# Host-side split of the image into column-parity planes, one DMA per image and per output half, and clipped row ranges in the first convolution's matmuls

A Trainium2 kernel in raw Bass, reviewed for correctness before it was run.

## The reference

~~~python
import numpy as np
import jax
import jax.numpy as jnp
def _softmax(x, axis=-1):
    return jax.nn.softmax(x, axis=axis)
def _gelu(x):
    return jax.nn.gelu(x, approximate=True)
def _silu(x):
    return jax.nn.silu(x)
def _sigmoid(x):
    return jax.nn.sigmoid(x)
def _layernorm(x, axis=-1, eps=1e-05):
    m = jnp.mean(x, axis=axis, keepdims=True)
    v = jnp.var(x, axis=axis, keepdims=True)
    return (x - m) / jnp.sqrt(v + eps)
def _scatter_add(tgt, idx, src, axis=0):
    return tgt.at[idx].add(src)
def _segment_sum(src, seg, n):
    return jax.ops.segment_sum(src, seg, n)
kernel_name = 'mk_conv_seq_d1_conv_nchw256_r4_f70084'
def setup_inputs(seed: int=0):
    np.random.seed(seed)
    _w = jnp.asarray
    def _rec_inputs():
        import jax
        import jax.numpy as jnp
        _gk = jax.random.key(seed)
        x = -0.0002091 + 1 * jax.random.normal(jax.random.fold_in(_gk, 1), (32, 64, 56, 56), jnp.float32)
        return x
    x = _rec_inputs()
    def _L0_conv_setup():
        import jax, jax.numpy as jnp
        import numpy as np
        EPS = 1e-05
        def _conv3x3(x, w, stride=1):
            return jax.lax.conv_general_dilated(x, w, window_strides=(stride, stride), padding=((1, 1), (1, 1)), dimension_numbers=('NCHW', 'OIHW', 'NCHW'))
        def _bn(x, gamma, beta, mean, var):
            inv = gamma * jax.lax.rsqrt(var + EPS)
            return x * inv[None, :, None, None] + (beta - mean * inv)[None, :, None, None]
        key = jax.random.key(seed)
        ks = jax.random.split(key, 11)
        N, C, H, W = (32, 64, 56, 56)
        x = jax.random.normal(ks[0], (N, C, H, W), dtype=jnp.float32)
        fan = C * 9
        w1 = jax.random.normal(ks[1], (C, C, 3, 3), dtype=jnp.float32) / np.sqrt(fan)
        w2 = jax.random.normal(ks[2], (C, C, 3, 3), dtype=jnp.float32) / np.sqrt(fan)
        g1 = jax.random.uniform(ks[3], (C,), dtype=jnp.float32, minval=0.5, maxval=1.5)
        b1 = jax.random.normal(ks[4], (C,), dtype=jnp.float32) * 0.1
        m1 = jax.random.normal(ks[5], (C,), dtype=jnp.float32) * 0.1
        v1 = jax.random.uniform(ks[6], (C,), dtype=jnp.float32, minval=0.5, maxval=1.5)
        g2 = jax.random.uniform(ks[7], (C,), dtype=jnp.float32, minval=0.5, maxval=1.5)
        b2 = jax.random.normal(ks[8], (C,), dtype=jnp.float32) * 0.1
        m2 = jax.random.normal(ks[9], (C,), dtype=jnp.float32) * 0.1
        v2 = jax.random.uniform(ks[10], (C,), dtype=jnp.float32, minval=0.5, maxval=1.5)
        return {'x': x, 'w1': w1, 'g1': g1, 'b1': b1, 'm1': m1, 'v1': v1, 'w2': w2, 'g2': g2, 'b2': b2, 'm2': m2, 'v2': v2}
    _L0_conv_all = _L0_conv_setup()
    _L0_conv_in = {k: v for k, v in _L0_conv_all.items() if k in ('w1', 'g1', 'b1', 'm1', 'v1', 'w2', 'g2', 'b2', 'm2', 'v2')}
    del _L0_conv_all
    return {'x': x, 'L0_conv_w1': _L0_conv_in['w1'], 'L0_conv_g1': _L0_conv_in['g1'], 'L0_conv_b1': _L0_conv_in['b1'], 'L0_conv_m1': _L0_conv_in['m1'], 'L0_conv_v1': _L0_conv_in['v1'], 'L0_conv_w2': _L0_conv_in['w2'], 'L0_conv_g2': _L0_conv_in['g2'], 'L0_conv_b2': _L0_conv_in['b2'], 'L0_conv_m2': _L0_conv_in['m2'], 'L0_conv_v2': _L0_conv_in['v2']}
def reference(x, L0_conv_w1, L0_conv_g1, L0_conv_b1, L0_conv_m1, L0_conv_v1, L0_conv_w2, L0_conv_g2, L0_conv_b2, L0_conv_m2, L0_conv_v2):
    import jax
    import jax.numpy as jnp
    def _L0_conv_ref(x, w1, g1, b1, m1, v1, w2, g2, b2, m2, v2):
        import jax, jax.numpy as jnp
        import numpy as np
        EPS = 1e-05
        def _conv3x3(x, w, stride=1):
            return jax.lax.conv_general_dilated(x, w, window_strides=(stride, stride), padding=((1, 1), (1, 1)), dimension_numbers=('NCHW', 'OIHW', 'NCHW'))
        def _bn(x, gamma, beta, mean, var):
            inv = gamma * jax.lax.rsqrt(var + EPS)
            return x * inv[None, :, None, None] + (beta - mean * inv)[None, :, None, None]
        identity = x
        out = jax.nn.relu(_bn(_conv3x3(x, w1, stride=1), g1, b1, m1, v1))
        out = _bn(_conv3x3(out, w2, stride=1), g2, b2, m2, v2)
        return jax.nn.relu(out + identity)
    def _gn(v, G=32, eps=1e-05):
        B_, C_, H_, W_ = v.shape
        g = v.reshape(B_, G, C_ // G, H_, W_)
        m = jnp.mean(g, axis=(2, 3, 4), keepdims=True)
        s = jnp.var(g, axis=(2, 3, 4), keepdims=True)
        return ((g - m) / jnp.sqrt(s + eps)).reshape(v.shape)
    def _ln_c(v, eps=1e-06):
        m = jnp.mean(v, axis=1, keepdims=True)
        s = jnp.var(v, axis=1, keepdims=True)
        return (v - m) / jnp.sqrt(s + eps)
    def _ln_t(v, eps=1e-05):
        m = jnp.mean(v, axis=-1, keepdims=True)
        s = jnp.var(v, axis=-1, keepdims=True)
        return (v - m) / jnp.sqrt(s + eps)
    def _to_tokens(v):
        B_, C_, H_, W_ = v.shape
        return v.reshape(B_, C_, H_ * W_).transpose(0, 2, 1)
    def _from_tokens(t, like):
        B_, C_, H_, W_ = like.shape
        return t.transpose(0, 2, 1).reshape(B_, C_, H_, W_)
    x = _L0_conv_ref(x, L0_conv_w1, L0_conv_g1, L0_conv_b1, L0_conv_m1, L0_conv_v1, L0_conv_w2, L0_conv_g2, L0_conv_b2, L0_conv_m2, L0_conv_v2)
    return x
_drawn_inputs = setup_inputs
def setup_inputs(seed=0):
    import zlib
    import numpy as np
    out = dict(_drawn_inputs(seed))
    spreads = {}
    factors = {}
    for name, (base, spread) in spreads.items():
        noise = np.random.default_rng([zlib.crc32(name.encode()), seed]).standard_normal(out[name].shape)
        drawn = base * np.exp(spread * noise) if base else spread * noise
        out[name] = jnp.asarray(drawn.astype(out[name].dtype))
    for name, factor in factors.items():
        out[name] = (out[name] * factor).astype(out[name].dtype)
    return out
~~~

## The kernel before

This version passed the check below.

~~~python
from contextlib import ExitStack
import concourse.bass as bass
from concourse import mybir
F32 = mybir.dt.float32
F32R = mybir.dt.float32r
ALU = mybir.AluOpType
ACT = mybir.ActivationFunctionType
EPS = 1e-5
XBUFS = 2
TBUFS = 4
OUTER = {1: {0: 0, 3: 1}, 2: {3: 0, 0: 1}}
WARM_UP = 5
EVEN, ODD, SUM_T1, SUM_T2 = range(4)
def residual_block(nc, x, w1, w2, params, out):
    N, C, H, W = x.shape
    P = 2 * C
    NQ = H // 2
    NP = NQ + 1
    WQ = W // 2
    assert P == 128 and N % 4 == 0
    HALF1 = ((0, (NP + 1) // 2), ((NP + 1) // 2, NP))
    HALF2 = ((0, NQ // 2), (NQ // 2, NQ))
    MAXN = HALF1[0][1] * WQ
    HPLANE = NP * (WQ + 1) + 1
    with ExitStack() as ctx:
        def sb(name, shape, dt=F32):
            return ctx.enter_context(nc.sbuf_tensor(name, shape, dt))
        def sem(name):
            return ctx.enter_context(nc.semaphore(name))
        x_sb = sb("x_sb", [P, XBUFS, NQ, W + 2])
        x_outer = sb("x_outer", [P, 2, NQ, WQ])
        x_inner = sb("x_inner", [P, TBUFS, 2, NQ, WQ])
        x_hi = sb("x_hi", [P, 2, 4, NQ + 2, WQ], F32R)
        x_lo = sb("x_lo", [P, 2, 4, NQ + 2, WQ], F32R)
        hidden = sb("hidden", [P, 2 * (HPLANE + 1)])
        t_inner = sb("t_inner", [P, 2, NP, WQ])
        t_outer = sb("t_outer", [P, 2, NP, WQ])
        t1_hi = sb("t1_hi", [P, NP, WQ], F32R)
        t1_lo = sb("t1_lo", [P, NP, WQ], F32R)
        h_hi = sb("h_hi", [P, 2, 2, NP, WQ], F32R)
        h_lo = sb("h_lo", [P, 2, 2, NP, WQ], F32R)
        z = sb("z", [P, 2, 2, MAXN])
        out_sb = sb("out_sb", [P, 2, NQ // 2, W])
        w_raw = {1: sb("w1_raw", [P, 3, 3, C]), 2: sb("w2_raw", [P, 3, 3, C])}
        bn = sb("bn", [P, 8 + 4 * C])
        var = sb("var", [P, 2 + 2 * C])
        inv = sb("inv", [P, 2 + 2 * C])
        tmp = sb("tmp", [P, 2 + 2 * C])
        bias = sb("bias", [P, 2])
        g_t = {1: sb("g1_t", [P, 4, 3, C]), 2: sb("g2_t", [P, 4, 3, C])}
        g_sum = {1: sb("g1_sum", [P, 3, C]), 2: sb("g2_sum", [P, 3, C])}
        wmat = {1: sb("w1_mat", [P, 4, 2, P]), 2: sb("w2_mat", [P, 4, 2, P])}
        w_hi = {1: sb("w1_hi", [P, 4, 2, P], F32R), 2: sb("w2_hi", [P, 4, 2, P], F32R)}
        w_lo = {1: sb("w1_lo", [P, 4, 2, P], F32R), 2: sb("w2_lo", [P, 4, 2, P], F32R)}
        psum = ctx.enter_context(nc.psum_tensor("psum", [P, 2, 4, 512], F32))
        x_in = [sem(f"x_in{i}") for i in range(XBUFS)]
        w_in = {1: sem("w1_in"), 2: sem("w2_in")}
        bn_in = sem("bn_in")
        x_zeroed = sem("x_zeroed")
        mat_zeroed = sem("mat_zeroed")
        zeroed = sem("zeroed")
        bits_set = sem("bits_set")
        var_ready = sem("var_ready")
        std_ready = sem("std_ready")
        inv_ready = sem("inv_ready")
        bn_step = {1: sem("bn_step1"), 2: sem("bn_step2")}
        scale_ready = {1: sem("scale1_ready"), 2: sem("scale2_ready")}
        bias_ready = sem("bias_ready")
        prep = {1: sem("prep1"), 2: sem("prep2")}
        outer_taps = {1: sem("outer_taps1"), 2: sem("outer_taps2")}
        sets = ("inner1", "outer1", "all2")
        mat_filled, mat_ready, whi_ready, wlo_ready = (
            {which: sem(f"{what}_{which}") for which in sets} for what in ("filled", "mat", "whi", "wlo"))
        tx_ready = {"inner": sem("tx_inner"), "outer": sem("tx_outer")}
        xhi_ready = {"inner": sem("xhi_inner"), "outer": sem("xhi_outer")}
        xlo_ready = {"inner": sem("xlo_inner"), "outer": sem("xlo_outer")}
        th_ready = {"t1": sem("th_t1"), "t2": sem("th_t2"), "outer": sem("th_outer")}
        hhi_ready = {"t1": sem("hhi_t1"), "outer": sem("hhi_outer")}
        hlo_ready = {"t1": sem("hlo_t1"), "outer": sem("hlo_outer")}
        inner = {1: sem("inner1"), 2: sem("inner2")}
        z_ready = {1: sem("z1_ready"), 2: sem("z2_ready")}
        res_ready = sem("res_ready")
        joined = {1: sem("joined1"), 2: sem("joined2")}
        outer = {1: sem("outer1"), 2: sem("outer2")}
        hidden_ready = sem("hidden_ready")
        out_ready = sem("out_ready")
        stored = [sem("stored_a"), sem("stored_b")]
        x_rows = x.rearrange("n c (j p) w -> n p c j w", p=2)
        out_rows = out.rearrange("n c (j p) w -> n p c j w", p=2)
        hid_data = hidden[:, 0:2 * (HPLANE + 1)].rearrange("p (s r) -> p s r", s=2)[:, :, 0:NP * (WQ + 1)] \
            .rearrange("p s (r c) -> p s r c", c=WQ + 1)
        hid_cols = hidden[:, 0:2 * HPLANE].rearrange("p (s r) -> p s r", s=2)[:, :, 0:NP * (WQ + 1)] \
            .rearrange("p s (r c) -> p s r c", c=WQ + 1)
        def wait(eng, semaphore, value):
            if isinstance(value, int) and value <= 0:
                return
            eng.wait_ge(semaphore, value)
        def run(eng, step):
            for s in (-1, 0, 1):
                step(s, s % 4)
            with eng.Fori(0, (N - 4) // 4) as turn:
                for k in range(4):
                    step(turn * 4 + (2 + k), (2 + k) % 4)
            for s in range(N - 2, N + 2):
                step(s, s % 4)
        def is_step(s, number):
            return isinstance(s, int) and s == number
        def there_is(s, image):
            return not isinstance(s, int) or 0 <= image < N
        X_BLOCKS = ((0, 0, 1, 0), (0, 1, 0, 0), (0, 1, 1, 1), (1, 0, 0, 1), (1, 0, 1, 2), (1, 1, 0, 2))
        HID_BLOCKS = ((0, 0, 0, 1), (0, 0, 1, 0), (0, 1, 0, 0), (1, 0, 1, 2), (1, 1, 0, 2), (1, 1, 1, 1))
        FILTERS = {"inner1": (1, slice(1, 3)), "outer1": (1, slice(0, 4, 3)), "all2": (2, slice(0, 4))}
        def chain(eng, semaphore):
            done = [0]
            def after(ins):
                done[0] += 1
                ins.then_inc(semaphore, 1)
                eng.wait_ge(semaphore, done[0])
            return after
        def double_inner_filters(eng, conv, after):
            w, g, total = w_raw[conv], g_t[conv], g_sum[conv]
            after(eng.tensor_tensor(total[:], w[:, :, 0, :], w[:, :, 2, :], ALU.add))
            eng.tensor_tensor(g[:, 1], total[:], w[:, :, 1, :], ALU.add)
            after(eng.tensor_tensor(g[:, 2], total[:], w[:, :, 1, :], ALU.subtract))
        def double_outer_filters(conv):
            nc.scalar.wait_ge(w_in[conv], 16)
            nc.scalar.activation(g_t[conv][:, 0], w_raw[conv][:, :, 0, :], ACT.Copy, scale=2.0)
            nc.scalar.activation(g_t[conv][:, 3], w_raw[conv][:, :, 2, :], ACT.Copy,
                                 scale=-2.0).then_inc(outer_taps[conv], 1)
        def fill_matrix(copy, which, blocks):
            conv, filters = FILTERS[which]
            for far, ki, mo, kh in blocks:
                half = slice(ki * C, ki * C + C)
                ins = copy(wmat[conv][half, filters, far, mo * C:mo * C + C], g_t[conv][half, filters, kh, :])
            ins.then_inc(mat_filled[which], 1)
        def scale_matrix(eng, which):
            conv, filters = FILTERS[which]
            eng.wait_ge(mat_filled[which], 1)
            eng.wait_ge(scale_ready[conv], 1)
            part = wmat[conv][:, filters].rearrange("p i f (s c) -> p i (f s) c", c=C)
            row = inv[:, 2 + (conv - 1) * C:2 + conv * C]
            scale = row.unsqueeze(1).unsqueeze(1).broadcast_to((P, part.shape[1], 4, C))
            eng.tensor_tensor(part, part, scale, ALU.mult).then_inc(mat_ready[which], 1)
        def high_weights(which):
            conv, part = FILTERS[which]
            nc.scalar.wait_ge(mat_ready[which], 1)
            nc.scalar.activation(w_hi[conv][:, part], wmat[conv][:, part], ACT.Copy).then_inc(whi_ready[which], 1)
        def low_weights(eng, which):
            conv, part = FILTERS[which]
            eng.wait_ge(whi_ready[which], 1)
            eng.tensor_tensor(w_lo[conv][:, part], wmat[conv][:, part], w_hi[conv][:, part].bitcast(F32),
                              ALU.subtract).then_inc(wlo_ready[which], 1)
        def newton_step(eng, after, part):
            after(eng.tensor_tensor(tmp[:, part], inv[:, part], inv[:, part], ALU.mult))
            after(eng.tensor_tensor(tmp[:, part], tmp[:, part], var[:, part], ALU.mult))
            after(eng.tensor_scalar(tmp[:, part], tmp[:, part], -0.5, 1.5, ALU.mult, ALU.add))
            after(eng.tensor_tensor(inv[:, part], inv[:, part], tmp[:, part], ALU.mult))
        def x_columns(k, parity):
            return x_sb[:, k % XBUFS, :, 1:W + 1].rearrange("p j (q s) -> p j q s", s=2)[:, :, :, parity]
        def x_full(which, k):
            full, places = (x_outer[:], slice(0, 2)) if which == "outer" else (x_inner[:, k], slice(2, 4))
            return full.rearrange("p s j q -> p s (j q)"), places
        def x_part(t, k, places):
            return t[:, k % 2, places, 1:NQ + 1, :].rearrange("p s j q -> p s (j q)")
        def hidden_rows(half):
            return slice(0, NP) if half is None else slice(*HALF1[half])
        def hidden_parts(which, b, half=None):
            rows = hidden_rows(half)
            if which == "t1":
                return t_inner[:, 0, rows], t1_hi[:, rows], t1_lo[:, rows]
            return t_outer[:, :, rows], h_hi[:, b, :, rows], h_lo[:, b, :, rows]
        def before_conv2(n):
            return (2, n - 1) if isinstance(n, int) and n == N - 1 else (1, n + 1)
        def load_parity(eng, n, k, parity):
            eng.dma_start(x_sb[parity * C:parity * C + C, k % XBUFS, :, 1:W + 1],
                          x_rows[n, parity]).then_inc(x_in[k % XBUFS], 16)
        block = ctx.enter_context(nc.Block())
        @block.sync
        def _(sp):
            def store(n, half):
                j0, j1 = HALF2[half]
                wait(sp, out_ready, 2 * n + half + 1)
                for parity in range(2):
                    sp.dma_start(out_rows[n, parity][:, j0:j1, :],
                                 out_sb[parity * C:parity * C + C, half]).then_inc(stored[half], 16)
            sp.dma_start(bn[:], params).then_inc(bn_in, 16)
            load_parity(sp, 0, 0, 0)
            sp.dma_start(w_raw[2][:], w2).then_inc(w_in[2], 16)
            def step(s, k):
                if not isinstance(s, int) or s + 2 < N:
                    wait(sp, tx_ready["outer"], s + 3 - XBUFS)
                    for parity in range(2):
                        load_parity(sp, s + 2, k + 2, parity)
                if there_is(s, s - 2):
                    store(s - 2, 0)
                    store(s - 2, 1)
            run(sp, step)
            for half in range(2):
                sp.wait_ge(stored[half], 32 * N)
        @block.gpsimd
        def _(pool):
            nc.gpsimd.memset(wmat[1][:], 0.0).then_inc(mat_zeroed, 1)
            nc.gpsimd.memset(x_sb[:, :, :, 0:1], 0.0).then_inc(x_zeroed, 1)
            nc.gpsimd.memset(x_sb[:, :, :, W + 1:W + 2], 0.0).then_inc(x_zeroed, 1)
            for t in (x_hi, x_lo):
                for b in range(2):
                    for row in (0, NQ + 1):
                        nc.gpsimd.memset(t[:, b, :, row, :].bitcast(F32), 0.0).then_inc(zeroed, 1)
            nc.gpsimd.memset(hidden[:], 0.0).then_inc(zeroed, 1)
            nc.gpsimd.memset(wmat[2][:], 0.0).then_inc(mat_zeroed, 1)
            after, row = chain(pool, bn_step[2]), slice(2 + C, 2 + 2 * C)
            pool.wait_ge(inv_ready, 2)
            newton_step(pool, after, row)
            after(pool.tensor_tensor(inv[:, row], inv[:, row], bn[:, 8 + C:8 + 2 * C], ALU.mult))
            pool.tensor_scalar(inv[:, row], inv[:, row], 0.5, None, ALU.mult).then_inc(scale_ready[2], 1)
            scale_matrix(pool, "inner1")
            scale_matrix(pool, "outer1")
            after = chain(pool, prep[2])
            pool.wait_ge(w_in[2], 16)
            double_inner_filters(pool, 2, after)
            scale_matrix(pool, "all2")
            low_weights(pool, "all2")
        @block.vector
        def _(dve):
            dve.wait_ge(w_in[1], 16)
            double_inner_filters(dve, 1, chain(dve, prep[1]))
            dve.wait_ge(mat_zeroed, 1)
            fill_matrix(nc.vector.tensor_copy, "inner1", X_BLOCKS)
            after, part, row = chain(dve, bn_step[1]), slice(0, 2 + C), slice(2, 2 + C)
            dve.wait_ge(std_ready, 1)
            nc.vector.reciprocal(inv[:, part], inv[:, part]).then_inc(inv_ready, 1)
            nc.vector.reciprocal(inv[:, 2 + C:], inv[:, 2 + C:]).then_inc(inv_ready, 1)
            dve.wait_ge(inv_ready, 1)
            newton_step(dve, after, part)
            nc.vector.tensor_tensor(inv[:, 0:2], inv[:, 0:2], bn[:, 0:2], ALU.mult)
            after(nc.vector.tensor_tensor(inv[:, row], inv[:, row], bn[:, 8:8 + C], ALU.mult))
            nc.vector.tensor_scalar(inv[:, row], inv[:, row], 0.5, None, ALU.mult).then_inc(scale_ready[1], 1)
            after(nc.vector.tensor_tensor(bias[:], bn[:, 6:8], inv[:, 0:2], ALU.mult))
            nc.vector.tensor_tensor(bias[:], bn[:, 4:6], bias[:], ALU.subtract).then_inc(bias_ready, 1)
            def sum_x(n, k):
                dve.wait_ge(x_in[k % XBUFS], (n - k % XBUFS) * (32 // XBUFS) + 32)
                wait(dve, res_ready, 2 * (n - TBUFS) + 2)
                nc.vector.tensor_tensor(x_inner[:, k, 0], x_columns(k, 0), x_columns(k, 1), ALU.add)
            def difference_x(n, k):
                nc.vector.tensor_tensor(x_inner[:, k, 1], x_columns(k, 1), x_columns(k, 0),
                                        ALU.subtract).then_inc(tx_ready["inner"], 1)
            def outer_x(n, k):
                wait(dve, xlo_ready["outer"], n)
                rows = x_sb[:, k % XBUFS]
                if is_step(n, 0):
                    dve.wait_ge(x_zeroed, 2)
                nc.vector.tensor_tensor(x_outer[:].rearrange("p s j q -> p j q s"),
                                        rows[:, :, 0:W].rearrange("p j (q s) -> p j q s", s=2),
                                        rows[:, :, 2:W + 2].rearrange("p j (q s) -> p j q s", s=2),
                                        ALU.subtract).then_inc(tx_ready["outer"], 1)
            def split_x(which, n, k):
                full, places = x_full(which, k)
                dve.wait_ge(xhi_ready[which], n + 1)
                nc.vector.tensor_tensor(x_part(x_lo, k, places), full,
                                        x_part(x_hi, k, places).bitcast(F32),
                                        ALU.subtract).then_inc(xlo_ready[which], 1)
            def join(conv, n, half, before):
                r0, r1 = (HALF1, HALF2)[conv - 1][half]
                width = (r1 - r0) * WQ
                dve.wait_ge(z_ready[conv], 2 * n + half + 1)
                dve.wait_ge(inner[conv], 2 * (2 * n + half) + 2)
                wait(dve, *((hidden_ready if before[0] == 1 else out_ready), 2 * before[1] + half + 1))
                t1 = psum[:, half, SUM_T1, 0:width].unsqueeze(1).broadcast_to((P, 2, width))
                nc.vector.tensor_tensor(psum[:, half, EVEN:ODD + 1, 0:width], t1, z[:, half, :, 0:width],
                                        ALU.add).then_inc(joined[conv], 1)
            def sum_hidden(n, half=None):
                rows = hidden_rows(half)
                dve.wait_ge(hidden_ready, 2 * n + (2 if half is None else half + 1))
                wait(dve, inner[2], 4 * n)
                nc.vector.tensor_tensor(t_inner[:, 0, rows], hid_data[:, 0, rows, 0:WQ], hid_data[:, 1, rows, 0:WQ],
                                        ALU.add).then_inc(th_ready["t1"], 1)
            def difference_hidden(n, half=None):
                rows = hidden_rows(half)
                nc.vector.tensor_tensor(t_inner[:, 1, rows], hid_data[:, 1, rows, 0:WQ], hid_data[:, 0, rows, 0:WQ],
                                        ALU.subtract).then_inc(th_ready["t2"], 1)
            def outer_hidden(n, half=None):
                rows = hidden_rows(half)
                wait(dve, hlo_ready["outer"], n)
                nc.vector.tensor_tensor(t_outer[:, :, rows], hid_cols[:, :, rows, 0:WQ],
                                        hid_cols[:, :, rows, 1:WQ + 1], ALU.subtract).then_inc(th_ready["outer"], 1)
            def split_hidden(which, n, b, half=None):
                full, hi, lo = hidden_parts(which, b, half)
                dve.wait_ge(hhi_ready[which], n + 1 + (half or 0))
                nc.vector.tensor_tensor(lo, full, hi.bitcast(F32), ALU.subtract).then_inc(hlo_ready[which], 1)
            def step(s, k):
                ahead, now, last = there_is(s, s + 1), there_is(s, s), there_is(s, s - 1)
                ka, kl = (k + 1) % 4, (k + 3) % 4
                if is_step(s, N):
                    sum_hidden(N - 1, 0)
                    difference_hidden(N - 1, 0)
                    outer_hidden(N - 1, 0)
                    sum_hidden(N - 1, 1)
                    join(2, N - 2, 1, before_conv2(N - 2))
                    split_hidden("t1", N - 1, kl % 2, 0)
                    split_hidden("outer", N - 1, kl % 2, 0)
                    outer_hidden(N - 1, 1)
                    difference_hidden(N - 1, 1)
                    split_hidden("t1", N - 1, kl % 2, 1)
                    join(2, N - 1, 0, before_conv2(N - 1))
                    split_hidden("outer", N - 1, kl % 2, 1)
                    return
                if there_is(s, s - 2):
                    join(2, s - 2, 1, before_conv2(s - 2))
                if last:
                    sum_hidden(s - 1)
                    difference_hidden(s - 1)
                    outer_hidden(s - 1)
                if now:
                    join(1, s, 0, (2, s - 2))
                if ahead:
                    sum_x(s + 1, ka)
                if last:
                    split_hidden("t1", s - 1, kl % 2)
                if ahead:
                    difference_x(s + 1, ka)
                if now:
                    join(1, s, 1, (2, s - 2))
                if ahead:
                    outer_x(s + 1, ka)
                if last:
                    split_hidden("outer", s - 1, kl % 2)
                if is_step(s, -1):
                    low_weights(dve, "inner1")
                if ahead:
                    split_x("inner", s + 1, ka)
                if last:
                    join(2, s - 1, 0, before_conv2(s - 1))
                if is_step(s, -1):
                    low_weights(dve, "outer1")
                if ahead:
                    split_x("outer", s + 1, ka)
            run(dve, step)
        @block.scalar
        def _(act):
            act.dma_start(w_raw[1][:], w1).then_inc(w_in[1], 16)
            load_parity(act, 0, 0, 1)
            act.wait_ge(bn_in, 16)
            nc.scalar.activation(var[:, 0:2], bn[:, 2:4], ACT.Copy, bias=EPS)
            nc.scalar.activation(var[:, 2:], bn[:, 8 + 2 * C:], ACT.Copy, bias=EPS).then_inc(var_ready, 1)
            act.wait_ge(var_ready, 1)
            nc.scalar.activation(inv[:], var[:], ACT.Sqrt).then_inc(std_ready, 1)
            def copy(to, taps):
                return nc.scalar.activation(to, taps, ACT.Copy)
            double_outer_filters(1)
            act.wait_ge(outer_taps[1], 1)
            act.wait_ge(mat_zeroed, 1)
            fill_matrix(copy, "outer1", X_BLOCKS)
            double_outer_filters(2)
            high_weights("inner1")
            def high_x(which, n, k):
                full, places = x_full(which, k)
                act.wait_ge(tx_ready[which], n + 1)
                wait(act, outer[1], 2 * (n - 1))
                nc.scalar.activation(x_part(x_hi, k, places), full, ACT.Copy).then_inc(xhi_ready[which], 1)
            def residual(n, k, half):
                j0, j1 = HALF2[half]
                width = (j1 - j0) * WQ
                before = before_conv2(n)
                act.wait_ge(joined[before[0]], 2 * before[1] + half + 1)
                for i, bank, share in ((0, SUM_T1, 0.5), (1, SUM_T2, -0.5)):
                    ins = nc.scalar.activation(psum[:, half, bank, 0:width],
                                               x_inner[:, k, i, j0:j1, :].rearrange("p j q -> p (j q)"),
                                               ACT.Copy, scale=share)
                ins.then_inc(res_ready, 1)
            def high_hidden(which, n, b, half=None):
                full, hi, _ = hidden_parts(which, b, half)
                act.wait_ge(th_ready[which], n + 1 + (half or 0))
                wait(act, *((inner[2], 4 * n) if which == "t1" else (outer[2], 2 * (n - 1))))
                nc.scalar.activation(hi, full, ACT.Copy).then_inc(hhi_ready[which], 1)
            def copy_sum(conv, n, half):
                r0, r1 = (HALF1, HALF2)[conv - 1][half]
                width = (r1 - r0) * WQ
                act.wait_ge(inner[conv], 2 * (2 * n + half) + 1)
                t2 = psum[:, half, SUM_T2, 0:width]
                nc.scalar.activation(z[:, half, 0, 0:width], t2, ACT.Identity, bias=bias[:, conv - 1:conv])
                nc.scalar.activation(z[:, half, 1, 0:width], t2, ACT.Identity, bias=bias[:, conv - 1:conv],
                                     scale=-1.0).then_inc(z_ready[conv], 1)
            def relu(rows, pairs, sums):
                return nc.scalar.activation(hid_data[rows, :, pairs, 0:WQ], sums[rows], ACT.Relu)
            def relu_hidden(n, half):
                k0, k1 = HALF1[half]
                act.wait_ge(outer[1], 2 * n + half + 1)
                wait(act, th_ready["outer"], n)
                src = psum[:, half, EVEN:ODD + 1, 0:(k1 - k0) * WQ].rearrange("p s (r q) -> p s r q", q=WQ)
                if half == 0:
                    relu(slice(0, C), 0, src[:, :, 0, :])
                    relu(slice(0, P), slice(1, k1), src[:, :, 1:, :]).then_inc(hidden_ready, 1)
                else:
                    end = k1 - k0 - 1
                    relu(slice(C, P), NP - 1, src[:, :, end, :])
                    relu(slice(0, P), slice(k0, NP - 1), src[:, :, 0:end, :]).then_inc(hidden_ready, 1)
            def relu_out(n, half):
                j0, j1 = HALF2[half]
                act.wait_ge(outer[2], 2 * n + half + 1)
                wait(act, stored[half], 32 * n)
                nc.scalar.activation(
                    out_sb[:, half].rearrange("p j (q s) -> p s j q", s=2),
                    psum[:, half, EVEN:ODD + 1, 0:(j1 - j0) * WQ].rearrange("p s (j q) -> p s j q", q=WQ),
                    ACT.Relu).then_inc(out_ready, 1)
            def step(s, k):
                ahead, now, last = there_is(s, s + 1), there_is(s, s), there_is(s, s - 1)
                ka, kl = (k + 1) % 4, (k + 3) % 4
                if is_step(s, N):
                    residual(N - 1, kl, 0)
                    high_hidden("t1", N - 1, kl % 2, 0)
                    relu_hidden(N - 1, 1)
                    high_hidden("outer", N - 1, kl % 2, 0)
                    relu_out(N - 2, 0)
                    copy_sum(2, N - 1, 0)
                    high_hidden("t1", N - 1, kl % 2, 1)
                    residual(N - 1, kl, 1)
                    high_hidden("outer", N - 1, kl % 2, 1)
                    relu_out(N - 2, 1)
                    copy_sum(2, N - 1, 1)
                    return
                if is_step(s, 0):
                    act.wait_ge(prep[2], 2)
                    act.wait_ge(outer_taps[2], 1)
                    act.wait_ge(mat_zeroed, 2)
                    fill_matrix(copy, "all2", HID_BLOCKS)
                    act.wait_ge(bias_ready, 1)
                    act.wait_ge(zeroed, 9)
                if last:
                    relu_hidden(s - 1, 1)
                if now:
                    copy_sum(1, s, 0)
                if last:
                    high_hidden("t1", s - 1, kl % 2)
                if there_is(s, s - 2):
                    relu_out(s - 2, 0)
                if now:
                    copy_sum(1, s, 1)
                if last:
                    residual(s - 1, kl, 0)
                if there_is(s, s - 2):
                    relu_out(s - 2, 1)
                if last:
                    high_hidden("outer", s - 1, kl % 2)
                    copy_sum(2, s - 1, 0)
                    residual(s - 1, kl, 1)
                if is_step(s, 0):
                    high_weights("all2")
                if ahead:
                    high_x("inner", s + 1, ka)
                if is_step(s, -1):
                    high_weights("outer1")
                if now:
                    relu_hidden(s, 0)
                if ahead:
                    high_x("outer", s + 1, ka)
                if last:
                    copy_sum(2, s - 1, 1)
            run(act, step)
        @block.tensor
        def _(pe):
            def sum_products(conv, half, i, bank, passes, onto):
                r0, r1 = (HALF1, HALF2)[conv - 1][half]
                width = (r1 - r0) * WQ
                todo = [(far, t, w) for far in range(2) for t, w in passes]
                for at, (far, t, w) in enumerate(todo):
                    moving = t[:, r0 + far:r1 + far, :].rearrange("p r q -> p (r q)")
                    ins = nc.tensor.matmul(psum[:, half, bank, 0:width], w[:, i, far, :], moving,
                                           start=not onto and at == 0, stop=at == len(todo) - 1,
                                           skip_group_check=onto)
                return ins
            def passes_of(conv, i, b):
                if (conv, i) == (2, 2):
                    return ((t_inner[:, 1], wmat[2]),)
                if conv == 1:
                    place = (OUTER[1] | {1: 2, 2: 3})[i]
                    hi, lo = x_hi[:, b, place], x_lo[:, b, place]
                elif i == 1:
                    hi, lo = t1_hi, t1_lo
                else:
                    hi, lo = h_hi[:, b, OUTER[2][i]], h_lo[:, b, OUTER[2][i]]
                return (hi, w_hi[conv]), (hi, w_lo[conv]), (lo, w_hi[conv])
            def inner_products_2(n, half, more=0):
                pe.wait_ge(th_ready["t2"], n + 1 + more)
                pe.wait_ge(res_ready, 2 * n + half + 1)
                sum_products(2, half, 2, SUM_T2, passes_of(2, 2, 0), True).then_inc(inner[2], 1)
                pe.wait_ge(hlo_ready["t1"], n + 1 + more)
                sum_products(2, half, 1, SUM_T1, passes_of(2, 1, 0), True).then_inc(inner[2], 1)
            def outer_products(conv, n, b, half):
                pe.wait_ge(joined[conv], 2 * n + half + 1)
                for i, bank in ((0, EVEN), (3, ODD)):
                    ins = sum_products(conv, half, i, bank, passes_of(conv, i, b), True)
                ins.then_inc(outer[conv], 1)
            pe.wait_ge(zeroed, 9)
            for half in range(2):
                for bank in (EVEN, ODD):
                    nc.tensor.matmul(psum[:, half, bank, 0:MAXN], hidden[:, 0:P], hidden[:, 0:MAXN],
                                     start=True, stop=True).then_inc(bits_set, 1)
            for _ in range(WARM_UP):
                nc.tensor.matmul(psum[:, 1, ODD, 0:MAXN], hidden[:, 0:P], hidden[:, 0:MAXN],
                                 start=True, stop=True).then_inc(bits_set, 1)
            pe.wait_ge(wlo_ready["inner1"], 1)
            def step(s, k):
                now, last, store = there_is(s, s), there_is(s, s - 1), there_is(s, s - 2)
                if is_step(s, N):
                    for half in range(2):
                        outer_products(2, N - 2, k % 2, half)
                        inner_products_2(N - 1, half, half)
                    return
                for half in range(2):
                    if now:
                        pe.wait_ge(xlo_ready["inner"], s + 1)
                        wait(pe, joined[2], 2 * (s - 2) + half + 1)
                        for i, bank in ((2, SUM_T2), (1, SUM_T1)):
                            sum_products(1, half, i, bank, passes_of(1, i, k % 2), False).then_inc(inner[1], 1)
                    if store:
                        pe.wait_ge(hlo_ready["outer"], s if is_step(s, N + 1) else s - 1)
                        outer_products(2, s - 2, k % 2, half)
                if is_step(s, 1):
                    pe.wait_ge(wlo_ready["all2"], 1)
                for half in range(2):
                    if last:
                        inner_products_2(s - 1, half)
                    if is_step(s, 0):
                        pe.wait_ge(wlo_ready["outer1"], 1)
                    if now:
                        pe.wait_ge(xlo_ready["outer"], s + 1)
                        outer_products(1, s, k % 2, half)
            run(pe, step)
def kernel(**inputs):
    import numpy as np
    import concourse.bacc as bacc
    from concourse.bass_utils import run_bass_kernel_spmd
    given = {name: np.asarray(a) for name, a in inputs.items()}
    arrays = {"x": np.ascontiguousarray(given["x"])}
    for layer in (1, 2):
        w = np.transpose(given[f"L0_conv_w{layer}"], (1, 2, 3, 0))
        arrays[f"w{layer}"] = np.ascontiguousarray(np.concatenate([w, w]))
    columns = np.stack([given[f"L0_conv_{name}{layer}"] for name in "gvbm" for layer in (1, 2)], axis=1)
    columns = np.concatenate([columns, columns])
    row = np.concatenate([given[f"L0_conv_{name}{layer}"] for name in "gv" for layer in (1, 2)])
    arrays["params"] = np.concatenate([columns, np.broadcast_to(row, (len(columns), len(row)))], axis=1)
    nc = bacc.Bacc("TRN2", target_bir_lowering=False, num_devices=1)
    dram = {name: nc.dram_tensor(f"{name}_dram", a.shape, mybir.dt.from_np(a.dtype), kind="ExternalInput").ap()
             for name, a in arrays.items()}
    out = nc.dram_tensor("out_dram", arrays["x"].shape, F32, kind="ExternalOutput").ap()
    residual_block(nc, dram["x"], dram["w1"], dram["w2"], dram["params"], out)
    result = run_bass_kernel_spmd(nc, [{f"{name}_dram": a for name, a in arrays.items()}], core_ids=[0])
    return result.results[0]["out_dram"]
~~~

## The change

The host now packs each image as even and odd column planes with their zero columns in place, so one contiguous DMA over 128 partitions loads an image and the on-chip zeroing of the borders goes away. VectorE then reads unit-stride columns instead of every second element. The output is stored in the same planar form, one DMA per half, and the host interleaves it again. In the first convolution the matmuls skip the zero rows above and below the image, and the product that covers the whole bank width is issued first so that it can start the accumulation group.

~~~diff
--- before.py
+++ after.py
@@ -6,14 +6,16 @@
 ALU = mybir.AluOpType
 ACT = mybir.ActivationFunctionType
 EPS = 1e-5
 XBUFS = 2
+ROWS, COLUMNS = 56, 56
 TBUFS = 4
-OUTER = {1: {0: 0, 3: 1}, 2: {3: 0, 0: 1}}
+OUTER = {1: {3: 0, 0: 1}, 2: {3: 0, 0: 1}}
 WARM_UP = 5
 EVEN, ODD, SUM_T1, SUM_T2 = range(4)
 def residual_block(nc, x, w1, w2, params, out):
-    N, C, H, W = x.shape
+    N, _, C, _ = x.shape
+    H, W = ROWS, COLUMNS
     P = 2 * C
     NQ = H // 2
     NP = NQ + 1
     WQ = W // 2
@@ -21,14 +23,15 @@
     HALF1 = ((0, (NP + 1) // 2), ((NP + 1) // 2, NP))
     HALF2 = ((0, NQ // 2), (NQ // 2, NQ))
     MAXN = HALF1[0][1] * WQ
     HPLANE = NP * (WQ + 1) + 1
+    XPLANE = NQ * (WQ + 1) + 1
     with ExitStack() as ctx:
         def sb(name, shape, dt=F32):
             return ctx.enter_context(nc.sbuf_tensor(name, shape, dt))
         def sem(name):
             return ctx.enter_context(nc.semaphore(name))
-        x_sb = sb("x_sb", [P, XBUFS, NQ, W + 2])
+        x_sb = sb("x_sb", [P, XBUFS, 2 * (XPLANE + 1)])
         x_outer = sb("x_outer", [P, 2, NQ, WQ])
         x_inner = sb("x_inner", [P, TBUFS, 2, NQ, WQ])
         x_hi = sb("x_hi", [P, 2, 4, NQ + 2, WQ], F32R)
         x_lo = sb("x_lo", [P, 2, 4, NQ + 2, WQ], F32R)
@@ -39,9 +42,9 @@
         t1_lo = sb("t1_lo", [P, NP, WQ], F32R)
         h_hi = sb("h_hi", [P, 2, 2, NP, WQ], F32R)
         h_lo = sb("h_lo", [P, 2, 2, NP, WQ], F32R)
         z = sb("z", [P, 2, 2, MAXN])
-        out_sb = sb("out_sb", [P, 2, NQ // 2, W])
+        out_sb = sb("out_sb", [P, 2, 2, (NQ // 2) * WQ])
         w_raw = {1: sb("w1_raw", [P, 3, 3, C]), 2: sb("w2_raw", [P, 3, 3, C])}
         bn = sb("bn", [P, 8 + 4 * C])
         var = sb("var", [P, 2 + 2 * C])
         inv = sb("inv", [P, 2 + 2 * C])
@@ -55,9 +58,8 @@
         psum = ctx.enter_context(nc.psum_tensor("psum", [P, 2, 4, 512], F32))
         x_in = [sem(f"x_in{i}") for i in range(XBUFS)]
         w_in = {1: sem("w1_in"), 2: sem("w2_in")}
         bn_in = sem("bn_in")
-        x_zeroed = sem("x_zeroed")
         mat_zeroed = sem("mat_zeroed")
         zeroed = sem("zeroed")
         bits_set = sem("bits_set")
         var_ready = sem("var_ready")
@@ -84,10 +86,10 @@
         outer = {1: sem("outer1"), 2: sem("outer2")}
         hidden_ready = sem("hidden_ready")
         out_ready = sem("out_ready")
         stored = [sem("stored_a"), sem("stored_b")]
-        x_rows = x.rearrange("n c (j p) w -> n p c j w", p=2)
-        out_rows = out.rearrange("n c (j p) w -> n p c j w", p=2)
+        x_rows = x.rearrange("n p c r -> n (p c) r")
+        out_rows = out.rearrange("n p c s (h r) -> n (p c) h s r", h=2)
         hid_data = hidden[:, 0:2 * (HPLANE + 1)].rearrange("p (s r) -> p s r", s=2)[:, :, 0:NP * (WQ + 1)] \
             .rearrange("p s (r c) -> p s r c", c=WQ + 1)
         hid_cols = hidden[:, 0:2 * HPLANE].rearrange("p (s r) -> p s r", s=2)[:, :, 0:NP * (WQ + 1)] \
             .rearrange("p s (r c) -> p s r c", c=WQ + 1)
@@ -154,10 +156,13 @@
             after(eng.tensor_tensor(tmp[:, part], inv[:, part], inv[:, part], ALU.mult))
             after(eng.tensor_tensor(tmp[:, part], tmp[:, part], var[:, part], ALU.mult))
             after(eng.tensor_scalar(tmp[:, part], tmp[:, part], -0.5, 1.5, ALU.mult, ALU.add))
             after(eng.tensor_tensor(inv[:, part], inv[:, part], tmp[:, part], ALU.mult))
+        def x_planes(k, step):
+            cells = x_sb[:, k % XBUFS, 0:2 * step].rearrange("p (s r) -> p s r", s=2)
+            return cells[:, :, 0:NQ * (WQ + 1)].rearrange("p s (j c) -> p s j c", c=WQ + 1)
         def x_columns(k, parity):
-            return x_sb[:, k % XBUFS, :, 1:W + 1].rearrange("p j (q s) -> p j q s", s=2)[:, :, :, parity]
+            return x_planes(k, XPLANE + 1)[:, parity, :, 0:WQ]
         def x_full(which, k):
             full, places = (x_outer[:], slice(0, 2)) if which == "outer" else (x_inner[:, k], slice(2, 4))
             return full.rearrange("p s j q -> p s (j q)"), places
         def x_part(t, k, places):
@@ -170,39 +175,32 @@
                 return t_inner[:, 0, rows], t1_hi[:, rows], t1_lo[:, rows]
             return t_outer[:, :, rows], h_hi[:, b, :, rows], h_lo[:, b, :, rows]
         def before_conv2(n):
             return (2, n - 1) if isinstance(n, int) and n == N - 1 else (1, n + 1)
-        def load_parity(eng, n, k, parity):
-            eng.dma_start(x_sb[parity * C:parity * C + C, k % XBUFS, :, 1:W + 1],
-                          x_rows[n, parity]).then_inc(x_in[k % XBUFS], 16)
+        def load(eng, n, k):
+            eng.dma_start(x_sb[:, k % XBUFS, :], x_rows[n]).then_inc(x_in[k % XBUFS], 16)
         block = ctx.enter_context(nc.Block())
         @block.sync
         def _(sp):
             def store(n, half):
-                j0, j1 = HALF2[half]
                 wait(sp, out_ready, 2 * n + half + 1)
-                for parity in range(2):
-                    sp.dma_start(out_rows[n, parity][:, j0:j1, :],
-                                 out_sb[parity * C:parity * C + C, half]).then_inc(stored[half], 16)
+                sp.dma_start(out_rows[n][:, half], out_sb[:, half]).then_inc(stored[half], 16)
             sp.dma_start(bn[:], params).then_inc(bn_in, 16)
-            load_parity(sp, 0, 0, 0)
+            load(sp, 0, 0)
             sp.dma_start(w_raw[2][:], w2).then_inc(w_in[2], 16)
             def step(s, k):
                 if not isinstance(s, int) or s + 2 < N:
                     wait(sp, tx_ready["outer"], s + 3 - XBUFS)
-                    for parity in range(2):
-                        load_parity(sp, s + 2, k + 2, parity)
+                    load(sp, s + 2, k + 2)
                 if there_is(s, s - 2):
                     store(s - 2, 0)
                     store(s - 2, 1)
             run(sp, step)
             for half in range(2):
-                sp.wait_ge(stored[half], 32 * N)
+                sp.wait_ge(stored[half], 16 * N)
         @block.gpsimd
         def _(pool):
             nc.gpsimd.memset(wmat[1][:], 0.0).then_inc(mat_zeroed, 1)
-            nc.gpsimd.memset(x_sb[:, :, :, 0:1], 0.0).then_inc(x_zeroed, 1)
-            nc.gpsimd.memset(x_sb[:, :, :, W + 1:W + 2], 0.0).then_inc(x_zeroed, 1)
             for t in (x_hi, x_lo):
                 for b in range(2):
                     for row in (0, NQ + 1):
                         nc.gpsimd.memset(t[:, b, :, row, :].bitcast(F32), 0.0).then_inc(zeroed, 1)
@@ -237,22 +235,18 @@
             nc.vector.tensor_scalar(inv[:, row], inv[:, row], 0.5, None, ALU.mult).then_inc(scale_ready[1], 1)
             after(nc.vector.tensor_tensor(bias[:], bn[:, 6:8], inv[:, 0:2], ALU.mult))
             nc.vector.tensor_tensor(bias[:], bn[:, 4:6], bias[:], ALU.subtract).then_inc(bias_ready, 1)
             def sum_x(n, k):
-                dve.wait_ge(x_in[k % XBUFS], (n - k % XBUFS) * (32 // XBUFS) + 32)
+                dve.wait_ge(x_in[k % XBUFS], (n - k % XBUFS) * (16 // XBUFS) + 16)
                 wait(dve, res_ready, 2 * (n - TBUFS) + 2)
                 nc.vector.tensor_tensor(x_inner[:, k, 0], x_columns(k, 0), x_columns(k, 1), ALU.add)
             def difference_x(n, k):
                 nc.vector.tensor_tensor(x_inner[:, k, 1], x_columns(k, 1), x_columns(k, 0),
                                         ALU.subtract).then_inc(tx_ready["inner"], 1)
             def outer_x(n, k):
                 wait(dve, xlo_ready["outer"], n)
-                rows = x_sb[:, k % XBUFS]
-                if is_step(n, 0):
-                    dve.wait_ge(x_zeroed, 2)
-                nc.vector.tensor_tensor(x_outer[:].rearrange("p s j q -> p j q s"),
-                                        rows[:, :, 0:W].rearrange("p j (q s) -> p j q s", s=2),
-                                        rows[:, :, 2:W + 2].rearrange("p j (q s) -> p j q s", s=2),
+                cells = x_planes(k, XPLANE)
+                nc.vector.tensor_tensor(x_outer[:], cells[:, :, :, 0:WQ], cells[:, :, :, 1:WQ + 1],
                                         ALU.subtract).then_inc(tx_ready["outer"], 1)
             def split_x(which, n, k):
                 full, places = x_full(which, k)
                 dve.wait_ge(xhi_ready[which], n + 1)
@@ -337,9 +331,8 @@
             run(dve, step)
         @block.scalar
         def _(act):
             act.dma_start(w_raw[1][:], w1).then_inc(w_in[1], 16)
-            load_parity(act, 0, 0, 1)
             act.wait_ge(bn_in, 16)
             nc.scalar.activation(var[:, 0:2], bn[:, 2:4], ACT.Copy, bias=EPS)
             nc.scalar.activation(var[:, 2:], bn[:, 8 + 2 * C:], ACT.Copy, bias=EPS).then_inc(var_ready, 1)
             act.wait_ge(var_ready, 1)
@@ -396,13 +389,11 @@
                     relu(slice(0, P), slice(k0, NP - 1), src[:, :, 0:end, :]).then_inc(hidden_ready, 1)
             def relu_out(n, half):
                 j0, j1 = HALF2[half]
                 act.wait_ge(outer[2], 2 * n + half + 1)
-                wait(act, stored[half], 32 * n)
-                nc.scalar.activation(
-                    out_sb[:, half].rearrange("p j (q s) -> p s j q", s=2),
-                    psum[:, half, EVEN:ODD + 1, 0:(j1 - j0) * WQ].rearrange("p s (j q) -> p s j q", q=WQ),
-                    ACT.Relu).then_inc(out_ready, 1)
+                wait(act, stored[half], 16 * n)
+                nc.scalar.activation(out_sb[:, half], psum[:, half, EVEN:ODD + 1, 0:(j1 - j0) * WQ],
+                                     ACT.Relu).then_inc(out_ready, 1)
             def step(s, k):
                 ahead, now, last = there_is(s, s + 1), there_is(s, s), there_is(s, s - 1)
                 ka, kl = (k + 1) % 4, (k + 3) % 4
                 if is_step(s, N):
@@ -460,12 +451,18 @@
         def _(pe):
             def sum_products(conv, half, i, bank, passes, onto):
                 r0, r1 = (HALF1, HALF2)[conv - 1][half]
                 width = (r1 - r0) * WQ
-                todo = [(far, t, w) for far in range(2) for t, w in passes]
+                whole = 1 - half if conv == 1 else 0
+                todo = [(far, t, w) for far in (whole, 1 - whole) for t, w in passes]
                 for at, (far, t, w) in enumerate(todo):
-                    moving = t[:, r0 + far:r1 + far, :].rearrange("p r q -> p (r q)")
-                    ins = nc.tensor.matmul(psum[:, half, bank, 0:width], w[:, i, far, :], moving,
+                    j0, j1 = r0 + far, r1 + far
+                    if conv == 1:
+                        j0, j1 = max(j0, 1), min(j1, NQ + 1)
+                    moving = t[:, j0:j1, :].rearrange("p r q -> p (r q)")
+                    first = (j0 - far - r0) * WQ
+                    ins = nc.tensor.matmul(psum[:, half, bank, first:first + (j1 - j0) * WQ],
+                                           w[:, i, far, :], moving,
                                            start=not onto and at == 0, stop=at == len(todo) - 1,
                                            skip_group_check=onto)
                 return ins
             def passes_of(conv, i, b):
@@ -530,9 +527,14 @@
     import numpy as np
     import concourse.bacc as bacc
     from concourse.bass_utils import run_bass_kernel_spmd
     given = {name: np.asarray(a) for name, a in inputs.items()}
-    arrays = {"x": np.ascontiguousarray(given["x"])}
+    batch, channels, height, width = given["x"].shape
+    planes = np.transpose(given["x"].reshape(batch, channels, height // 2, 2, width // 2, 2), (0, 3, 1, 5, 2, 4))
+    even = np.pad(planes[:, :, :, 0], ((0, 0),) * 4 + ((0, 1),)).reshape(batch, 2, channels, -1)
+    odd = np.pad(planes[:, :, :, 1], ((0, 0),) * 4 + ((1, 0),)).reshape(batch, 2, channels, -1)
+    between = ((0, 0),) * 3
+    arrays = {"x": np.concatenate([np.pad(even, between + ((0, 1),)), np.pad(odd, between + ((0, 3),))], axis=3)}
     for layer in (1, 2):
         w = np.transpose(given[f"L0_conv_w{layer}"], (1, 2, 3, 0))
         arrays[f"w{layer}"] = np.ascontiguousarray(np.concatenate([w, w]))
     columns = np.stack([given[f"L0_conv_{name}{layer}"] for name in "gvbm" for layer in (1, 2)], axis=1)
@@ -541,8 +543,9 @@
     arrays["params"] = np.concatenate([columns, np.broadcast_to(row, (len(columns), len(row)))], axis=1)
     nc = bacc.Bacc("TRN2", target_bir_lowering=False, num_devices=1)
     dram = {name: nc.dram_tensor(f"{name}_dram", a.shape, mybir.dt.from_np(a.dtype), kind="ExternalInput").ap()
              for name, a in arrays.items()}
-    out = nc.dram_tensor("out_dram", arrays["x"].shape, F32, kind="ExternalOutput").ap()
+    out = nc.dram_tensor("out_dram", (batch, 2, channels, 2, height * width // 4), F32, kind="ExternalOutput").ap()
     residual_block(nc, dram["x"], dram["w1"], dram["w2"], dram["params"], out)
     result = run_bass_kernel_spmd(nc, [{f"{name}_dram": a for name, a in arrays.items()}], core_ids=[0])
-    return result.results[0]["out_dram"]
+    found = result.results[0]["out_dram"].reshape(batch, 2, channels, 2, height // 2, width // 2)
+    return np.ascontiguousarray(np.transpose(found, (0, 2, 4, 1, 5, 3))).reshape(batch, channels, height, width)
~~~

## The check

The check is the build for the chip, then a run in the instruction-level simulator with its race detector on. The run must end, and the outputs must be finite and agree with the reference within bounds. The ways it can end:

A. it passes
B. a data race: two accesses to the same memory (SBUF, PSUM or DRAM) that nothing orders, a PSUM bank conflict among them
C. a semaphore race: a wait that different increments can meet, or an increment or clear that is not ordered with a wait and can change what the wait sees
D. deadlock or hang: instructions wait on each other for ever, whether the build finds the cycle, the simulator stops, or the run times out
E. NaN or inf turns up in an output or on the way
F. wrong values: finite, but they differ from the reference by more than the check allows
G. a read of memory that was never written or still holds another tile's data, or an access out of bounds
H. the build refuses the kernel: no space, an operand or instruction that the hardware rules do not allow, or a check of the builder such as low-precision accumulation
I. the chip stops the program with an error

## The review, before the run

**Host layout.** `XPLANE` is 28·29+1 = 813, so a buffer is 2·814 = 1628 floats. The host writes even rows as 28 values plus a zero (812), one pad, odd rows as a zero plus 28 values (812), then three pads: 813+815 = 1628.
- With step 814, the odd plane starts at 814, so `x_columns(k, 1)` skips the leading zero and reads odd[j,q]. The last index is 814+27·29+27 = 1624, in bounds.
- With step 813, plane 1 starts on the zero. `outer_x` then gives even[q]−even[q+1] in slot 0 and odd[q−1]−odd[q] in slot 1.
- The old code had those slots the other way round, and `OUTER[1]` is swapped to `{3: 0, 0: 1}` to match.
- Every byte of a buffer comes from the DMA, so removing the two memsets and `x_zeroed` leaves nothing unwritten.
- `np.pad` yields C-ordered arrays here, so the concatenation is C-ordered.

**x_in counts.** Each image is one DMA of 16. The wait `(n - k % XBUFS) * (16 // XBUFS) + 16` gives 16, 16, 32, 32 for n = 0 to 3, which is correct. The load of image s+2 waits for `tx_ready["outer"]` ≥ s+1. That follows VectorE's own wait on the previous fill and all three reads of the buffer, so two loads never share a semaphore in flight. The ScalarE half-load is gone and the SP load covers all partitions.

**x_zeroed as an ordering edge.** No other access leaned on it. `wmat[1]` is covered by `mat_zeroed`. The `x_hi`/`x_lo` memsets touch rows 0 and 29 while the splits write rows 1 to 28. `zeroed` still reaches 8+1 = 9.

**Store.** `out_sb[:, half]` is [128, 2, 392]. `out_rows[n][:, half]` has the same shape, with r = 392 equal to 14 rows of 28. `relu_out` waits for `16 * n`, and the tail waits for `16 * N`; one DMA per half per image meets both. The final transpose to (b, c, j, p, q, s) restores row 2j+p and column 2q+s.

**Clipped matmuls.** `HALF1` is (0,15) and (15,29).
- Half 0 takes far=1 first: rows 1 to 16, all 420 columns. Then far=0: rows 1 to 15, columns 28 to 420.
- Half 1 takes far=0 first: rows 15 to 29, all 392 columns. Then far=1: rows 16 to 29, columns 0 to 364.
- The skipped rows are exactly the zero rows.
- The `start` matmul covers every column that the group uses. As the Trainium skill's PSUM page says, the starting matmul clears the bits of the whole bank in its quadrants, and later ones add where the bit is set. A narrow start would have lost that; the `whole` ordering prevents it.
- For EVEN and ODD the bits come from the initial 420-column matmuls and are never cleared again. Convolution 2 adds over 392 columns of banks whose bits convolution 1 set.
- Convolution 2 keeps its order and ranges, since `whole` and `first` are 0 there and the clip stands under `if conv == 1`.

**Least trusted place.** Inner groups run with `skip_group_check=onto`, that is False, and the closing `stop` matmul covers only columns 28 to 420 or 0 to 364. A checker that tracked groups by exact output range could object to columns 0 to 28 that never see a stop. The same page describes the clearing unit as a whole bank by quadrant and the last flag as having no effect, so a check by zero region accepts it.

**Other checks.**
- SBUF grows by 8 floats, to about 198 KiB per partition, under the roughly 208 KiB usable.
- Access patterns have at most three free dimensions, as in `outer_hidden`.
- Matmul widths 364, 392 and 420 are even and stay in one bank.
- Reuse of `x_hi`, `x_lo` and `z` keeps its old waits.
- Numerics change only in summation order.

Chances: A 86%, B 2%, C 1%, D 1%, E 1%, F 2%, G 2%, H 4%, I 1%.
Forecast: A

## The result

The version passed the check. It also gave the right result on a Trainium2 chip.

## Which parts matter

Each of these was run through the same check:

- the change without its part at lines 400 to 548 (from `wait(act, stored[half], 32 * n)`) of the kernel before: was refused by the build ("AssertionError:  /   line 539, in kernel: residual_block(nc, dram["x"], dram["w1"], dram["w2"], dram["params"], out) /   line 22, in residual_block: assert P == 128 and N % 4 == 0")

## Why

The version passed the check and was right on a Trainium2 chip. The reasons below come from the code and one run with a part left out.

**Host packing and kernel shape.** `N, _, C, _ = x.shape` expects the packed [32, 2, 64, 1628] array. With lines 400 to 548 left as before, the host hands over the (32, 64, 56, 56) array. C is then 56 and P is 112, and the build stops at `assert P == 128 and N % 4 == 0`. That run shows that the new kernel side refuses the array the old host code hands over; the reverse pairing was not run. It stops before any instruction is made, so it says nothing about matmuls, semaphores or values.

**Two views of one buffer.** `x_planes(k, XPLANE + 1)` steps 814 and lands on odd[0], past the leading zero. `x_planes(k, XPLANE)` steps 813 and lands on that zero. Slot 0 of `x_outer` is therefore even[q]−even[q+1], and slot 1 is odd[q−1]−odd[q]. These slots are the reverse of the old ones, and `OUTER = {1: {3: 0, 0: 1}, ...}` reverses them back. Keeping the old map, or using one step for both views, would give finite wrong values (not run).

**Borders.** All 1628 floats of a buffer are written by `eng.dma_start(x_sb[:, k % XBUFS, :], x_rows[n])`. Nothing is left for the removed memsets or for `x_zeroed`.

**Counts.** Each image gives one increment of 16. `(n - k % XBUFS) * (16 // XBUFS) + 16` is 16, 16, 32, 32 for images 0 to 3. A load of image s+2 waits for `tx_ready["outer"]` at s+1. VectorE raises that after the last of its three reads of the buffer, so two fills never count on one semaphore at once. On the store side, `wait(act, stored[half], 16 * n)` and `sp.wait_ge(stored[half], 16 * N)` match one DMA per half. A 32 left in any of these waits would never be met (not run).

**Clipped matmuls.** In half 0, far=0 reads rows 1 to 15 and writes columns 28 to 420. In half 1, far=1 reads rows 16 to 29 and writes columns 0 to 364. `first = (j0 - far - r0) * WQ` keeps each product in its own columns, and the dropped rows are the zero rows. The guard `if conv == 1` matters because row 0 of the second convolution's operand holds real data.

**Bits left for the second convolution.** `residual` puts a non-zero seed into SUM_T1 and SUM_T2 with ScalarE, and the second convolution adds onto it without `start`. The Trainium skill's page on PSUM says that engine writes leave the bits alone and that a matmul adds only where the bit is set. The first convolution sets columns 0 to 420 in half 0 and 0 to 392 in half 1. The second uses 392 in each, so the seed is kept. Had both products of a group been clipped at the same edge, 28 columns would have lost their seed (not run).

**Group end.** The increment on `inner[1]` sits on the last matmul, which is now a narrow one. Program order on TensorE keeps it the last to finish.

**Not settled.** No run shows whether the order `(whole, 1 - whole)` is needed. By the bit rule the reverse order would also give right values: the narrow `start` clears the whole bank's bits, and the first wide product then overwrites the untouched columns. Whether the group check, left on for these matmuls, would accept that order was not run.

## On a chip

The result line reports a right answer on a Trainium2 chip, so values are settled for that run. Whether fewer DMAs and unit-stride reads made the kernel faster rests on nothing shown.

## The review in hindsight

The forecast was right. What decided it was working out both plane steps, 813 and 814, against the host's padding and the swapped `OUTER`, and then the column ranges of the first convolution's four products, two of them clipped.

One step is wrong: "A narrow start would have lost that; the `whole` ordering prevents it." It assumed that columns outside the starting matmul keep no right value. By the rule cited just before it, their bits are clear, so the first wide product overwrites them and later ones add. The sums would be the same up to rounding. The order may still matter to the group check, which the review rightly named as the least trusted place. The slip did not touch the forecast.

The bits that the second convolution needs were covered only briefly, without naming the non-zero residual seed that depends on them.

## What to carry to other kernels

When a layout moves to the host, recompute every view's start, step and last index against the padded array, and follow any swapped slot to the table that reads it. When several DMAs become one, recount every wait on their semaphores, the final one included. When matmul ranges are clipped, check that the group's union still sets the PSUM bits of every column on which a later matmul without `start` must add to an engine-written seed.
